# A change to a kernel

A Trainium2 kernel in raw Bass. Each change is traced through the code before it is run; then its result is given, and at the end why.

## The inputs

From the reference program:

~~~python
kernel_name = 'mk_flamingo_gated_d1_seqx_r4_3f2243'
~~~

The reference program's inputs, by name, type and shape:

~~~text
x: float32 [8, 112, 512]
ctx_2048: float32 [8, 375, 512]
g_xattn: float32 [1]
g_ffn: float32 [1]
L0_xattn_ln_w: float32 [512]
L0_xattn_ln_b: float32 [512]
L0_xattn_wq: float32 [2048, 512]
L0_xattn_wq_scale: float32 []
L0_xattn_q_in_scale: float32 [512]
L0_xattn_wqx: float32 [2048, 512]
L0_xattn_wqx_scale: float32 []
L0_xattn_qx_in_scale: float32 [512]
L0_xattn_wk: float32 [1024, 512]
L0_xattn_wk_scale: float32 []
L0_xattn_k_in_scale: float32 [512]
L0_xattn_wv: float32 [1024, 512]
L0_xattn_wv_scale: float32 []
L0_xattn_v_in_scale: float32 [512]
L0_xattn_w_kv_x: float32 [2048, 512]
L0_xattn_qln_w: float32 [128]
L0_xattn_qln_b: float32 [128]
L0_xattn_kln_w: float32 [128]
L0_xattn_kln_b: float32 [128]
L0_xattn_qxln_w: float32 [128]
L0_xattn_qxln_b: float32 [128]
L0_xattn_kxln_w: float32 [128]
L0_xattn_kxln_b: float32 [128]
L0_xattn_wproj: float32 [512, 4096]
L0_xattn_proj_w_scale: float32 []
L0_xattn_proj_in_scale: float32 []
L0_xattn_proj_smooth: float32 [4096]
L0_ffn_Wr: float32 [512, 8]
L0_ffn_Wg: float32 [8, 512, 512]
L0_ffn_Wu: float32 [8, 512, 512]
L0_ffn_Wd: float32 [8, 512, 512]
~~~

## The kernel

This version passes the check below. Parts that the changes do not touch are left out, as marked.

~~~python
from contextlib import ExitStack
import concourse.bass as bass
from concourse import mybir
F32 = mybir.dt.float32
F32R = mybir.dt.float32r
BF16 = mybir.dt.bfloat16
U16 = mybir.dt.uint16
U32 = mybir.dt.uint32
ALU = mybir.AluOpType
ACT = mybir.ActivationFunctionType
AX = mybir.AxisListType.X
P = 128
B, T, D = 8, 112, 512
TC, NC = 375, 3
CT = TC // NC
KB = D // P
NH, G, HD = 16, 8, 128
HPG = NH // G
GP = 4
HP = NH // GP
NT = B * T
EX, FF = 8, 512
FB = FF // P
HALF = NT // 2
TJ = NT // P
GROUP = ((0, 4), (4, TJ))
TI = 2 * TJ + EX - 1
# ... lines 28 to 31 left out
CQ, CQX, CK, CKX, CVX, CV = 0, 512, 1024, 1280, 1536, 1792
WC = 2048
USED = ((CQ, CQX), (CQX, CK), (CK, CKX), (CV, WC), (CKX, CV))
# ... lines 35 to 39 left out
def transformer_block(nc, x, ctxT, vecs, scalars, smooth, w_in, wproj, Wr, Wg, Wu, Wd, out):
    catd = nc.dram_tensor("cat_scratch", (GP * B, P, 8 * T), BF16)
    cat_w = catd.ap() if hasattr(catd, "ap") else catd
    normed = nc.dram_tensor("normed_rows", (NT, D), F32).ap()
    with ExitStack() as top:
# ... lines 45 to 54 left out
        ident = sb(top, "ident", [P, P])
# ... lines 56 to 61 left out
        with ExitStack() as c:
            xq = sb(c, "xq", [P, 4, KB, NT], BF16)
# ... lines 64 to 67 left out
            attention(nc, c, sb, ps, sem, x, vecs, scalars, smooth, ctxT, wproj, cat_w, vec, scal, gate,
                      proj_scale, ident, mhalf, epst, xq, smi, weights, shared, wp_load, cat_load, results)
        with ExitStack() as c:
            projected_experts(nc, c, sb, ps, sem, x, wproj, cat_w, (Wg, Wu, Wd), Wr, ident, mhalf, proj_scale,
                              gate, shared, wp_load, cat_load, results, normed, out)
class CentredWeights:
# ... lines 74 to 84 left out
    def means(self, v, g, k):
        mean = self.mean[:, bass.ds(k, 1), :].rearrange("p a b -> p (a b)")
# ... lines 87 to 89 left out
        v.tensor_reduce(mean, self.raw[:, bass.ds(k, 1), 0:LNC].rearrange("p a (h d) -> p (a h) d", d=HD),
                        AX, ALU.add).then_inc(self.sum, 1)
        v.wait_ge(self.sum, 4 * g + k + 1)
        v.tensor_tensor(mean, mean, self.wmul[:, bass.ds(k, 1), :].rearrange("p a b -> p (a b)"),
                        ALU.mult).then_inc(self.mu, 1)
    def centre(self, act, g, k, part):
# ... lines 96 to 98 left out
        block_k = bass.ds(k, 1)
        for h in range(4 * part, 4 * part + 4):
            cols = self.raw[:, block_k, h * HD:(h + 1) * HD].rearrange("p a b -> p (a b)")
            mean = self.mean[:, block_k, h:h + 1].rearrange("p a b -> p (a b)")
            if h < CKX // HD:
                n = 0 if h < CQX // HD else 1 if h < CK // HD else 2
                act.activation(cols, cols, ACT.Identity, bias=mean, scale=self.wsc[:, n, block_k])
            else:
                act.activation(cols, cols, ACT.Identity, bias=mean)
        if part == 2:
            cols = self.raw[:, block_k, CV:WC].rearrange("p a b -> p (a b)")
            act.activation(cols, cols, ACT.Copy, scale=self.wsc[:, 3, block_k]).then_inc(self.cen, 1)
class SplitWeights:
    def __init__(self, c, sb, sem):
        self.raw = [sb(c, f"raw_{n}", [P, KB, FF]) for n in "gud"]
        self.hi = [sb(c, f"hi_{n}", [P, 2 * KB, FF], F32R) for n in "gud"]
        self.lo = [sb(c, f"lo_{n}", [P, 2 * KB, FF], F32R) for n in "gud"]
# ... lines 116 to 122 left out
    def slot(self, half, e, n):
        at = (e + 1) % 2 * KB
        return flat(half[n][:, at:at + KB, :])
    def low(self, v, e, n):
        v.wait_ge(self.h_done[n], e + 1)
        v.tensor_tensor(self.slot(self.lo, e, n), flat(self.raw[n][:, :, :]),
                        self.slot(self.hi, e, n).bitcast(F32), ALU.subtract).then_inc(self.l_done[n], 1)
class Results:
# ... lines 131 to 138 left out
    def exponents(self, v, t):
# ... lines 140 to 146 left out
        v.tensor_scalar(e[:, :].bitcast(U16), e[:, :].bitcast(U16), TINY, UP, ALU.max, ALU.add).then_inc(self.rnd, 1)
    def rounded(self, v, t):
        v.wait_ge(self.rnd, 3 * t + 2)
        y = self.y[t % 2]
        v.tensor_tensor(y[:, :], y[:, :], self.e[:, :], ALU.add).then_inc(self.rnd, 1)
# ... lines 152 to 157 left out
def normed_rows(shared):
    return shared[:, KB * WC - TJ * D:].rearrange("p (j d) -> p j d", j=TJ)
def normed_channels(shared):
    return shared[:, 0:KB * NT].rearrange("p (k n) -> p k n", k=KB)
def flat(ap):
    return ap.rearrange("p a b -> p (a b)")
def cat_tile(shared):
    return shared[:, 4 * D:4 * D + B * 4 * T].bitcast(BF16).rearrange("p (b n) -> p b n", b=B)
# ... lines 166 to 189 left out
def attention(nc, c, sb, ps, sem, x, vecs, scalars, smooth, ctxT, wproj, catd, vec, scal, gate,
              proj_scale, ident, mhalf, epst, xq, smi, weights, shared, wp_load, cat_load, results):
# ... lines 192 to 217 left out
    at = HP * TC
    valx = work[:, at:at + 2 * NC * 256].rearrange("p (a k n) -> p a k n", a=2, k=NC)
    at += 2 * NC * 256
    pcrossT = work[:, at:at + NC * HP * T].rearrange("p (k h t) -> p k h t", k=NC, h=HP)
    xs = work[:, 0:TJ * D].rearrange("p (j d) -> p j d", j=TJ)
# ... lines 223 to 234 left out
    bank = ps(c, "bank", [P, 8, 512])
    p_proj = bank[:, 0:2, :]
    p_tr = bank[:, 2:4, :]
    p_self = bank[:, 4, :]
    p_cross = bank[:, 5:7, :]
    p_out = bank[:, 7, :]
    pt = bank[:, :, :].rearrange("p (k a) n -> p k (a n)", k=KB)
# ... lines 242 to 255 left out
    y_done = sem(c, "y_done")
# ... lines 257 to 300 left out
    def own_columns(eng, k):
        eng.wait_ge(weights.mu, k + 1)
        for n, (lo, hi) in enumerate(USED[:3]):
            heads = w_raw[:, k, lo:hi].rearrange("p (h d) -> p h d", d=HD)
            mean = weights.mean[:, k, lo // HD:hi // HD].unsqueeze(2).to_broadcast([P, (hi - lo) // HD, HD])
            eng.scalar_tensor_tensor(out=heads, in0=heads, scalar=weights.wsc[:, n, k:k + 1], in1=mean,
                                     op0=ALU.mult, op1=ALU.add)
        cols = w_raw[:, k, CV:WC]
        eng.tensor_scalar(cols, cols, weights.wsc[:, 3, k:k + 1], None, ALU.mult).then_inc(w_cen, 1)
    def split_low(eng, n):
        lo, hi = USED[n]
        return eng.tensor_tensor(w_lo[:, :, lo:hi], w_raw[:, :, lo:hi], w_hi[:, :, lo:hi].bitcast(F32), ALU.subtract)
    @block.sync
    def _(sp):
# ... lines 315 to 325 left out
        tokens = x.rearrange("b t d -> (b t) d")
        sp.dma_start(xs[:, 0, :], tokens[0:P, :]).then_inc(x_in[0], 16)
# ... lines 328 to 330 left out
        for j in range(1, TJ):
            sp.dma_start(xs[:, j, :], tokens[j * P:(j + 1) * P, :]).then_inc(x_in[j], 16)
# ... lines 333 to 338 left out
        for gp in range(GP):
# ... lines 340 to 347 left out
            else:
# ... lines 349 to 351 left out
                for n in range(4):
                    sp.dma_start(shared[:, n * D:(n + 1) * D], wproj[0, n]).then_inc(wp_load[n], 16)
# ... lines 354 to 361 left out
    def _(pool):
        pool.sem_inc(cl_done, 3)
        pool.memset(ident[:, :], 0.0).then_inc(pool_self, 1)
# ... lines 365 to 367 left out
        pool.affine_select(out=ident[:, :], in_=ident[:, :], compare_op=ALU.not_equal, fill=1.0,
                           base=0, pattern=[[-1, P]], channel_multiplier=1).then_inc(const_done, 1)
        for j in range(TJ):
            one = slice(j, j + 1)
# ... lines 372 to 377 left out
        def rstd(s, j):
            rows, lo, hi = STAT[j]
# ... lines 380 to 383 left out
            pool.tensor_tensor(va[0:rows, lo:hi], ss[0:rows, lo:hi], epst[0:rows, lo:hi],
                               ALU.add).then_inc(va_done, 1)
# ... lines 386 to 390 left out
            pool.tensor_tensor(rs[0:rows, lo:hi], va[0:rows, lo:hi], mhalf[0:rows, lo:hi],
# ... lines 392 to 421 left out
    def _(act):
# ... lines 423 to 428 left out
        def w_high(g, n, change):
# ... lines 430 to 436 left out
            lo, hi = USED[n]
            act.activation(w_hi[:, :, lo:hi], w_raw[:, :, lo:hi], ACT.Copy).then_inc(wh_done[n], 1)
        def c_high(s, k):
            act.wait_ge(c_in_done[k], 16 * (lin(s) + 1))
            act.wait_ge(pj_rdy, pj_no(before(s), 3 + k))
            act.activation(flat(c_hi[:, k, :, :]), flat(c_raw[:, k, :, :]), ACT.Copy).then_inc(ch_done, 1)
        def squares(s, j, n):
# ... lines 444 to 449 left out
            act.activation(sq[:, j % 2, 0:n], p_proj[:, j % 2, 0:n], ACT.Square,
                           scale=float(HD) ** -0.5).then_inc(pj_done, 1)
        def summed_squares(s, j):
            act.wait_ge(va_done, st_no(before(s), j))
            act.wait_ge(pj_done, pj_no(s, j) - 1)
            rows, lo, hi = STAT[j]
            kept = sqx if j >= 3 else sq[:, j % 2, :]
            for h in range(hi - lo):
                part = slice(h * HD, (h + 1) * HD)
                last = act.activation(kept[0:rows, part], p_proj[0:rows, j % 2, part], ACT.Square,
                                      scale=float(HD) ** -0.5, accum_out=ss[0:rows, lo + h:lo + h + 1])
            last.then_inc(pj_done, 1)
        def take(s, j):
            bank, par = p_proj[:, j % 2, :], s[1] % 2
# ... lines 464 to 468 left out
            if j < 2:
                act.activation((nq, nqx)[j][:, :], bank, ACT.Copy)
                squares(s, j, 512)
            elif j == 2:
                act.wait_ge(ou_rdy, 2 * lin(s))
                own = act.activation(val[0:T, par, :], bank[0:T, 256:512], ACT.Copy)
                if has_tile(s):
                    act.activation(nk[:, :], bank[:, 0:256], ACT.Copy)
# ... lines 477 to 479 left out
            else:
                act.activation(nkx[0:CT, j - 3, :], bank[0:CT, 0:256], ACT.Copy)
                act.activation(valx[0:CT, par, j - 3, :], bank[0:CT, 256:512], ACT.Copy)
                summed_squares(s, j)
        def turned(t, n):
# ... lines 485 to 491 left out
            if n >= 3:
                act.activation(kxT[:, n - 3, :], turn_bank(n)[:, 0:TC], ACT.Identity, bias=b,
                               scale=w).then_inc(t_done, 1)
# ... lines 495 to 499 left out
            act.activation(dst[:, u % 2, :, T - own:T], src[:, :, 0:own], ACT.Identity, bias=b, scale=w)
            act.activation(dst[:, 1 - u % 2, :, 0:P - own], src[:, :, own:P], ACT.Identity, bias=b,
                           scale=w).then_inc(t_done, 1)
# ... lines 503 to 516 left out
        def scaled_inputs(k):
            for n in range(4):
                last = act.activation(xq[:, n, k, :], pt[:, k, 0:NT], ACT.Identity, bias=xof[:, n, k:k + 1],
                                      scale=xsc[:, n, k:k + 1])
            last.then_inc(y_done, 1)
# ... lines 522 to 592 left out
        for j in range(TJ):
            act.wait_ge(rstd_done, j + 1)
            act.activation(xs[:, j, :], xs[:, j, :], ACT.Identity, bias=shift[:, j:j + 1],
                           scale=root[:, j:j + 1]).then_inc(normed, 1)
# ... lines 597 to 599 left out
    def _(pe):
# ... lines 601 to 605 left out
        def of_tokens(out, n, rows, lo, w, g, *blocks):
            if g is not None:
                for block in blocks: pe.wait_ge(wh_done[block], g + 1)
            for i in range(2 * KB):
# ... lines 610 to 612 left out
                m = pe.matmul(out, xqs[:, n, k, 0:rows], (w_hi, w_lo)[i // KB][:, k, lo:lo + w],
                              start=(i == 0), stop=(i == 2 * KB - 1))
            return m
        def project(s, j, g=None):
            pe.wait_ge(pj_done, pj_no(s, j) - (1 if j == 0 and s == (0, 1) else 2))
            bank = p_proj[:, j % 2, :]
            if j == 0 or not has_tile(s):
                pe.wait_ge(xqs_done, lin(s) + 1)
            if s == FIRST and j == 3:
                pe.wait_ge(y_done, 1)
            if j < 2:
                m = of_tokens(bank, j, P, (CQ, CQX)[j], 512, g, j)
            elif j == 2:
                if has_tile(s):
                    of_tokens(bank[:, 0:256], 2, P, CK, 256, g, 2)
                m = of_tokens(bank[0:T, 256:512], 3, T, CV, 256, g, 3)
            else:
# ... lines 630 to 632 left out
                for i in range(3 * KB):
# ... lines 634 to 637 left out
                    m = pe.matmul(bank[0:CT, :], a[:, ch, k, :], w[:, k, CKX:CV],
# ... lines 639 to 651 left out
        def turn(t, n):
            pe.wait_ge(ln_done, st_no(t, (0, 1, 2, 5, 5)[n]))
            bank_free(t, n)
            if n < 3:
                src = (nq, nqx, nk)[n]
                for h in range((4, 4, 2)[n]):
                    m = pe.transpose(turn_bank(n)[:, h * P:(h + 1) * P], src[:, h * P:(h + 1) * P], ident[:, :])
            else:
                for k in range(NC):
                    m = pe.transpose(turn_bank(n)[:, k * CT:(k + 1) * CT],
                                     nkx[0:CT, k, (n - 3) * P:(n - 2) * P], ident[0:CT, 0:CT])
# ... lines 663 to 677 left out
        def turn_self(t):
            pe.wait_ge(ns_done, lin(t) + 2)
            bank_free(t, 5)
            for h in range(HP):
                m = pe.transpose(p_tr[0:T, 0, h * T:(h + 1) * T], pself[0:T, h, :], ident[0:T, 0:T])
            m.then_inc(tr_rdy, 1)
        def turn_cross(t, h):
            pe.wait_ge(nx_done, 4 * (lin(t) + 1) + h + 1)
            bank_free(t, 6 + h)
            for k in range(NC):
                m = pe.transpose(p_tr[0:CT, 1 - h % 2, k * T:(k + 1) * T], pcross[0:T, h, k * CT:(k + 1) * CT],
                                 ident[0:T, 0:T])
# ... lines 690 to 765 left out
        for j in range(TJ):
            pe.wait_ge(normed, j + 1)
            for k in range(KB):
                m = pe.transpose(pt[:, k, j * P:(j + 1) * P], xs[:, j, k * P:(k + 1) * P], ident[:, :])
# ... lines 770 to 772 left out
    def _(v):
# ... lines 774 to 780 left out
        CH = 3
        def smooth_of(g):
            v.wait_ge(ya_done, 2 * B * g + 2)
            v.tensor_copy(smg[:, :], smi[:, bass.ds(g, 1), :].rearrange("p a b -> p (a b)"))
# ... lines 785 to 787 left out
        def w_low_half(g, n, half):
            v.wait_ge(wh_done[n], g + 1)
            (lo, hi), ks = USED[n], slice(2 * half, 2 * half + 2)
            last = v.tensor_tensor(w_lo[:, ks, lo:hi], w_raw[:, ks, lo:hi], w_hi[:, ks, lo:hi].bitcast(F32),
# ... lines 792 to 799 left out
        def statistics(j):
# ... lines 801 to 806 left out
            v.tensor_scalar(mv[:, j, 1:2], mv[:, j, 1:2], 1.0 + EPS, EPS * EPS, ALU.mult,
                            ALU.add).then_inc(stat_done, 1)
# ... lines 809 to 816 left out
        def other_columns():
# ... lines 818 to 820 left out
            link(v.tensor_reduce(mean, heads, AX, ALU.add))
            link(v.tensor_scalar(mean, mean, -1.0 / HD, None, ALU.mult))
            v.tensor_tensor(heads, heads, mean.unsqueeze(3).to_broadcast([P, KB, 2, HD]), ALU.add).then_inc(wx_cen, 1)
        def scales_of_weights():
# ... lines 825 to 829 left out
            for n, (lo, hi) in enumerate(((0, 4), (4, 8), (8, 10))):
                last = v.tensor_scalar(wmul[:, :, lo:hi], wsc[:, n, :].unsqueeze(2).to_broadcast([P, KB, hi - lo]),
# ... lines 832 to 841 left out
        def own_means(k):
            mean = weights.mean[:, k, 0:CKX // HD]
            v.wait_ge(weights.in_done[k], 32)
            v.tensor_reduce(mean, w_raw[:, k, 0:CKX].rearrange("p (h d) -> p h d", d=HD),
                            AX, ALU.add).then_inc(weights.sum, 1)
            v.wait_ge(weights.sum, k + 1)
            v.tensor_tensor(mean, mean, weights.wmul[:, k, 0:CKX // HD], ALU.mult).then_inc(weights.mu, 1)
        def rounding(u, half, first, last):
            y = xq[:, :, 2 * half:2 * half + 2, u * P:(u + 1) * P]
            e = re[:, :, :, :]
            v.wait_ge(y_done, 2 * half + 2)
            for n in range(first, last + 1):
# ... lines 854 to 856 left out
                elif n == 1:
                    ins = v.tensor_scalar(e.bitcast(U16), e.bitcast(U16), TINY, UP, ALU.max, ALU.add)
                else:
                    ins = v.tensor_tensor(y, y, e, (ALU.add, ALU.subtract)[n - 2])
# ... lines 861 to 872 left out
        def sums(s, j):
            rows, lo, hi = STAT[j]
# ... lines 875 to 877 left out
            v.tensor_reduce(ss[0:rows, lo:hi],
                            sq[0:rows, j % 2, 0:(hi - lo) * HD].rearrange("p (h d) -> p h d", d=HD),
                            AX, ALU.add).then_inc(rd_done, 1)
        def scale(s, j):
            rows, lo, hi = STAT[j]
# ... lines 883 to 885 left out
            v.tensor_tensor(buf, buf, rs[0:rows, lo:hi].unsqueeze(2).to_broadcast([rows, hi - lo, HD]),
# ... lines 887 to 928 left out
        def last_step(s, t, g, change):
# ... lines 930 to 942 left out
            scale(s, 3)
# ... lines 944 to 949 left out
            scale(s, 4)
            if change == "keys":
                w_low_half(g, 1, 1)
                smoothed(t, 1)
                scale(s, 5)
                w_low(g, 2)
                w_low(g, 3)
            else:
                scale(s, 5)
                smoothed(t, 1)
        def step(s, t, g, change, k):
# ... lines 961 to 980 left out
            if A: scale(s, 0)
# ... lines 982 to 986 left out
            if A: scale(s, 1)
# ... lines 988 to 991 left out
            if A: scale(s, 2)
            if Q and not A: smoothed(t, 0)
            if A: inputs((s[0], s[1] + 1))
            if A: scale(s, 3)
            if spread: rounding(s[1] + 2, 1, 0, 1)
            if Q: smoothed(t, 1)
            if A: scale(s, 4)
            if change is None and g is not None and s[1] <= KB: weights.means(v, g, s[1] - 1)
            if change == "queries": w_low(g, 0)
            if A: scale(s, 5)
# ... lines 1002 to 1005 left out
            if change == "first":
                w_low(g, 4)
                own_means(3)
                for j in range(KB):
                    own_columns(v, j)
                rounding(0, 0, 0, 3)
                rounding(0, 1, 0, 3)
                inputs(s)
                for n in range(4):
                    w_low(g, n)
                rounding(1, 0, 0, 3)
                rounding(1, 1, 0, 3)
                inputs((s[0], s[1] + 1))
                constants()
                smooth_of(g)
                v.sem_inc(rd_done, 3)
                for j in (3, 4, 5, 0, 1, 2):
                    scale(s, j)
                rounding(2, 0, 0, 3)
                rounding(2, 1, 0, 3)
        for j in range(TJ):
            statistics(j)
        scales_of_inputs()
        scales_of_weights()
        other_columns()
        own_means(0)
        own_means(1)
        own_means(2)
        passes(v, step)
STAT = ((P, 0, 4), (P, 4, 8), (P, 8, 10), (CT, 10, 12), (CT, 12, 14), (CT, 14, 16))
def projected_experts(nc, c, sb, ps, sem, x, wproj, catd, W, Wr, ident, mhalf, proj_scale, gate,
                      shared, w_load, cat_load, results, normed, out):
    NB, LB = 8, 4
    N = 2 * NB
    M = N * GP // 2
    CH = 2 * TJ
    wr = sb(c, "wr", [P, KB, EX])
    x1 = sb(c, "x1", [P, TJ, D])
    ffn = SplitWeights(c, sb, sem)
    hi, lo, l_done = ffn.hi, ffn.lo, ffn.l_done
    w_raw = shared[:, 0:4 * D].rearrange("p (r d) -> p r d", r=4)
    odd = sb(c, "p_cat", [P, B * NB * T], BF16)
    cat = (cat_tile(shared), odd[:, :].rearrange("p (b n) -> p b n", b=B))
    xs = normed_rows(shared)
    xT = normed_channels(shared)
    st = sb(c, "st1", [P, TJ, 6])
    mv = sb(c, "mv1", [P, TJ, 2])
    rstd = sb(c, "rstd1", [P, TJ])
    shift = sb(c, "shift", [P, TJ])
    acc = ps(c, "p_acc", [P, TJ, D])
# ... lines 1056 to 1061 stand in the diff
    pr = sb(c, "pr", [P, TJ, EX])
    m1 = sb(c, "m1", [P, TJ])
    idx = sb(c, "idx", [P, TJ, EX], U32)
    idf = sb(c, "idf", [P, TJ, 2])
    one_hot = sb(c, "one_hot", [P, 2, TJ, EX])
    chosen = sb(c, "chosen", [P, TJ, EX], BF16)
    full = sb(c, "full", [P, EX, TJ])
    n_tiles = sb(c, "n_tiles", [P, EX])
    upto = sb(c, "upto", [P, EX, EX])
    ends = sb(c, "ends", [P, EX + 1])
    of_tile = sb(c, "of_tile", [P, TI])
    tab = sb(c, "tab", [P, TI + EX], U32)
    place = sb(c, "place", [P, TJ, EX])
    picked = sb(c, "picked", [P, 2, TJ, EX])
    slot_f = sb(c, "slot_f", [P, CH])
    slot = sb(c, "slot", [P, CH], U32)
    lane = sb(c, "lane", [P, CH], U32)
    tile = sb(c, "tile", [P, CH], U32)
    lane_f = sb(c, "lane_f", [P, CH], BF16)
    tile_f = sb(c, "tile_f", [P, CH])
    g_rest = sb(c, "g_rest", [P, 3, CH])
    g_part = sb(c, "g_part", [P, 3, CH], BF16)
    blk = sb(c, "blk", [P, 2, TI])
    row = sb(c, "row", [P, TI])
    of_row = sb(c, "of_row", [P, 2, TI], U32)
    gate_of = sb(c, "gate_of", [P, 2, TI])
    expert_no = sb(c, "expert_no", [P, EX])
    tile_no = sb(c, "tile_no", [P, TI])
    lane_no = sb(c, "lane_no", [P, P])
    lane_bf = sb(c, "lane_bf", [P, P], BF16)
    block_row = sb(c, "block_row", [P, TJ])
    block_no = sb(c, "block_no", [P, 2, TJ])
    part_no = sb(c, "part_no", [P, 1])
    le = sb(c, "le", [P, EX, EX])
    tri = sb(c, "tri", [P, P])
    tri_bf = sb(c, "tri_bf", [P, P], BF16)
    ones_bf = sb(c, "ones_bf", [P, P], BF16)
    minus = sb(c, "minus", [P, P], F32R)
    def in_odd(at, n, dt):
        return odd[:, at:at + n] if dt is BF16 else odd[:, at:at + 2 * n].bitcast(dt)
    y = in_odd(0, 2 * D, F32).rearrange("p (r d) -> p r d", r=2)
    lane_hot = in_odd(4 * D, CH * P, BF16).rearrange("p (n l) -> p n l", n=CH)
    at = 4 * D + CH * P
    tile_hot = in_odd(at, CH * TI, F32).rearrange("p (n i) -> p n i", n=CH)
    at += 2 * CH * TI
    where = in_odd(at, CH * 2 * TI, BF16).rearrange("p (n a i) -> p n a i", n=CH, a=2)
    at += CH * 2 * TI
    share = in_odd(at, CH * 3 * TI, BF16).rearrange("p (n a i) -> p n a i", n=CH, a=3)
    at += CH * 3 * TI
    past = in_odd(at, TI * EX, F32).rearrange("p (i e) -> p i e", i=TI)
    xr = shared[:, 0:3 * D].rearrange("p (r d) -> p r d", r=3)
    xh = sb(c, "xh", [P, 2, D], F32R)
    xl = sb(c, "xl", [P, 2, D], F32R)
    sg, up_out, hf = (results.held[:, 2 * k * FF:2 * (k + 1) * FF].bitcast(F32) for k in range(3))
# ... lines 1116 to 1121 stand in the diff
    wr_in = sem(c, "wr_in")
    hi_done = sem(c, "ph_done")
    lo_done = sem(c, "pl_done")
    cr_done = sem(c, "cr_done")
    mm_done = sem(c, "pm_done")
    acc_done = sem(c, "acc_done")
    x1_done = sem(c, "x1_done")
    bn_done = sem(c, "bn_done")
    ag_done = sem(c, "ag_done")
    stat_done = sem(c, "stat_done1")
    rstd_pow = sem(c, "rstd_pow")
    rstd_done = sem(c, "rstd_done1")
    norm_done = sem(c, "norm_done1")
    tr_done = sem(c, "tr_done1")
    xT_done = sem(c, "xT_done")
    lg_rdy = sem(c, "lg_rdy")
    normed_kept = sem(c, "normed_kept")
    out_kept = sem(c, "out_kept")
    const_done = sem(c, "const_done2")
    pool_self = sem(c, "pool_self2")
    top_cen = sem(c, "top_cen")
    ex_done = sem(c, "lg_exp")
    chosen_done = sem(c, "chosen_done")
    rank_rdy = sem(c, "rank_rdy")
    tab_done = sem(c, "tab_done")
    hot_done = sem(c, "hot_done")
    where_rdy = sem(c, "where_rdy")
    row_done = sem(c, "row_done")
    share_done = sem(c, "share_done")
    share_rdy = sem(c, "share_rdy")
    gate_done = sem(c, "gate_done")
    dve = sem(c, "dve_chain2")
    xr_in = [sem(c, f"xr_in{r}") for r in range(3)]
    tx_rdy = sem(c, "tx_rdy")
    xh_done = sem(c, "xh_done")
    sx_rdy = sem(c, "sx_rdy2")
    xl_done = sem(c, "xl_done")
    g_rdy = sem(c, "g_rdy")
    u_rdy = sem(c, "u_rdy")
    sg_done = sem(c, "sg_done")
    up_done = sem(c, "up_done")
    hf_done = sem(c, "hf_done")
    th_rdy = sem(c, "th_rdy")
    hh_done = sem(c, "hh_done")
    sh_rdy = sem(c, "sh_rdy")
    hl_done = sem(c, "hl_done")
    dn_rdy = sem(c, "dn_rdy")
    y_done = sem(c, "y_done2")
    added = sem(c, "added")
    block = c.enter_context(nc.Block())
    tokens = out.rearrange("b t d -> (b t) d")
    @block.sync
    def _(sp):
# ... lines 1175 to 1201 left out
        out_b = tokens.rearrange("(j p) d -> p j d", p=P)
# ... lines 1203 to 1211 left out
    def _(pool):
# ... lines 1213 to 1226 left out
        pool.memset(ones_bf[:, :], 1.0).then_inc(pool_self, 1)
        pool.memset(ends[:, 0:1], 0.0).then_inc(pool_self, 1)
        pool.wait_ge(pool_self, 10)
        pool.affine_select(out=le[:, :, :], in_=le[:, :, :], compare_op=ALU.is_ge, fill=0.0, base=0,
                           pattern=[[1, EX], [-1, EX]], channel_multiplier=0).then_inc(pool_self, 1)
        pool.affine_select(out=tri[:, :], in_=tri[:, :], compare_op=ALU.is_gt, fill=0.0, base=0,
                           pattern=[[1, P]], channel_multiplier=-1).then_inc(pool_self, 1)
        pool.memset(block_row[:, 0:1], -1.0).then_inc(const_done, 1)
        pool.wait_ge(pool_self, 12)
        pool.tensor_scalar(minus[:, :], ident[:, :], -1.0, None, ALU.mult).then_inc(const_done, 1)
        pool.tensor_copy(tri_bf[:, :], tri[:, :]).then_inc(const_done, 1)
        pool.tensor_copy(lane_bf[:, :], lane_no[:, :]).then_inc(const_done, 1)
        for j in range(TJ):
            one = slice(j, j + 1)
            pool.wait_ge(stat_done, j + 1)
            pool.tensor_tensor(rstd[:, one], mv[:, j, 1:2], mhalf[:, 0:1], ALU.pow).then_inc(rstd_pow, 1)
            pool.wait_ge(rstd_pow, j + 1)
            pool.tensor_tensor(shift[:, one], mv[:, j, 0:1], rstd[:, one], ALU.mult).then_inc(rstd_done, 1)
        def gather(i):
            if i >= 3:
                pool.wait_ge(tx_rdy, i - 2)
            pool.indirect_dma_start(
                out=xr[:, i % 3, :], out_offset=None, in_=normed[:, :],
                in_offset=bass.IndirectOffsetOnAxis(ap=of_row[:, 0, i:i + 1], axis=0)).then_inc(xr_in[i % 3], 16)
        def product(i):
            pool.wait_ge(sg_done, i + 1)
            pool.wait_ge(up_done, i + 1)
            if i >= 1:
                pool.wait_ge(th_rdy, i)
            pool.tensor_tensor(hf[:, :], sg[:, :], up_out[:, :], ALU.mult).then_inc(hf_done, 1)
        def add(i):
            pool.wait_ge(y_done, i + 1)
            if i >= 1:
                pool.wait_ge(added, 16 * i)
            pool.indirect_dma_start(
                out=tokens[:, :], out_offset=bass.IndirectOffsetOnAxis(ap=of_row[:, 1, i:i + 1], axis=0),
                in_=y[:, i % 2, :], in_offset=None, bounds_check=NT - 1, oob_is_err=False,
                compute_op=ALU.add).then_inc(added, 16)
        pool.wait_ge(normed_kept, 32)
        pool.wait_ge(row_done, 1)
        for i in range(3):
            gather(i)
        pool.wait_ge(row_done, 2)
        pool.wait_ge(out_kept, 32)
        for i in range(TI):
            product(i)
            if i >= 1:
# ... lines 1274 to 1281 stand in the diff
            act.wait_ge(w_load[m % 4], 16 * (m // 4 + 1))
            if m >= 8:
                act.wait_ge(mm_done, m - 7)
            act.activation(w_half(hi, m), w_raw[:, m % 4, :], ACT.Copy).then_inc(hi_done, 1)
        def first_expert_high(n):
            act.wait_ge(ffn.load[n], 16)
            act.activation(ffn.slot(hi, 0, n), flat(ffn.raw[n][:, :, :]), ACT.Copy).then_inc(ffn.h_done[n], 1)
        for m in range(M):
            weights_high(m)
            if m in (18, 20, 22):
                first_expert_high((m - 18) // 2)
        def rows_normed(j):
            act.wait_ge(rstd_done, j + 1)
            act.activation(xs[:, j, :], x1[:, j, :], ACT.Identity, bias=shift[:, j:j + 1],
                           scale=rstd[:, j:j + 1]).then_inc(norm_done, 1)
        def channels(j):
            act.wait_ge(tr_done, j + 1)
            act.activation(xT[:, :, j * P:(j + 1) * P], acc[:, j, :].rearrange("p (k t) -> p k t", k=KB),
                           ACT.Copy).then_inc(xT_done, 1)
        act.wait_ge(lo_done, M)
        rows_normed(0)
        rows_normed(1)
        for j in range(TJ - 3):
            channels(j)
            rows_normed(j + 2)
        channels(TJ - 3)
        rows_normed(TJ - 1)
        channels(TJ - 2)
        channels(TJ - 1)
        act.wait_ge(top_cen, 1)
        act.activation(pr[:, :, :], pr[:, :, :], ACT.Exp).then_inc(ex_done, 1)
        def rows_high(i):
            act.wait_ge(tx_rdy, i + 1)
            if i >= 2:
                act.wait_ge(u_rdy, i - 1)
            act.activation(xh[:, i % 2, :], p_x[:, :], ACT.Copy).then_inc(xh_done, 1)
        def rows_low(i):
            act.wait_ge(sx_rdy, i + 1)
            act.activation(xl[:, i % 2, :], p_x[:, :], ACT.Copy).then_inc(xl_done, 1)
        def gated(i):
            act.wait_ge(g_rdy, i + 1)
            if i >= 1:
                act.wait_ge(hf_done, i)
            act.activation(sg[:, :], pg[:, :], ACT.Silu).then_inc(sg_done, 1)
        def upward(i):
            act.wait_ge(u_rdy, i + 1)
            if i >= 1:
                act.wait_ge(hf_done, i)
            act.activation(up_out[:, :], pu[:, :], ACT.Copy).then_inc(up_done, 1)
        def inner_high(i):
# ... lines 1332 to 1350 stand in the diff
            gated(i)
            if i >= 1:
                inner_low(i - 1)
            upward(i)
# ... lines 1355 to 1364 stand in the diff
        def ready(m):
            pe.wait_ge(hi_done, m + 1)
            pe.wait_ge(lo_done, m + 1)
            pe.wait_ge(cr_done, m + 1)
        def block_of(m, j):
            for part, half in enumerate((hi, lo)):
                mm = pe.matmul(acc[:, j, :], catr(m)[:, j * P:(j + 1) * P], w_half(half, m),
                               start=(m == 0 and part == 0), stop=(m == M - 1 and part == 1),
                               skip_group_check=True)
            return mm
        for m in range(M - LB):
            ready(m)
            for j in range(TJ):
                mm = block_of(m, j)
            mm.then_inc(mm_done, 1)
        def last_blocks(j):
            for m in range(M - LB, M):
                if j == 0:
                    ready(m)
                mm = block_of(m, j)
            mm.then_inc(acc_done, 1)
        def turn_normed(j):
            pe.wait_ge(norm_done, j + 1)
            for k in range(KB):
                t = pe.transpose(acc[:, j, k * P:(k + 1) * P], xs[:, j, k * P:(k + 1) * P], ident[:, :])
            t.then_inc(tr_done, 1)
        def logits(j):
            pe.wait_ge(xT_done, j + 1)
            for k in range(KB):
                mm = pe.matmul(acc[:, j, 0:EX], xT[:, k, j * P:(j + 1) * P], wr[:, k, :],
                               start=(k == 0), stop=(k == KB - 1))
            mm.then_inc(lg_rdy, 1)
        pe.wait_ge(wr_in, 16)
        last_blocks(0)
        last_blocks(1)
        for j in range(2, TJ):
            last_blocks(j)
            if j >= 3:
                logits(j - 3)
            turn_normed(j - 2)
        turn_normed(TJ - 2)
        logits(TJ - 3)
        turn_normed(TJ - 1)
        logits(TJ - 2)
        logits(TJ - 1)
        pe.wait_ge(const_done, 4)
        pe.wait_ge(chosen_done, TJ - 1)
        last = TJ - 1
        ranks = p_rank[:, 0:TJ * EX].rearrange("p (j e) -> p j e", e=EX)
        for j in range(last):
            pe.matmul(p_count[:, 0:EX], ones_bf[:, :], chosen[:, j, :], start=(j == 0), stop=False)
        pe.matmul(ranks[:, 0:last, :], tri_bf[:, :], chosen[:, 0:last, :], start=True, stop=False,
                  skip_group_check=True)
        for j in range(last - 1):
            pe.matmul(ranks[:, j + 1:last, :], ones_bf[:, :],
                      chosen[:, j, :].unsqueeze(1).to_broadcast([P, last - 1 - j, EX]),
                      start=False, stop=(j == last - 2), skip_group_check=True)
        for j in range(last):
            pe.matmul(ranks[:, last, :], ones_bf[:, :], chosen[:, j, :], start=(j == 0), stop=False,
                      skip_group_check=True)
        pe.wait_ge(chosen_done, TJ)
        pe.matmul(p_count[:, 0:EX], ones_bf[:, :], chosen[:, last, :], start=False, stop=True)
        pe.matmul(ranks[:, last, :], tri_bf[:, :], chosen[:, last, :], start=False, stop=True,
                  skip_group_check=True).then_inc(rank_rdy, 1)
        pe.wait_ge(hot_done, 1)
        for n in range(CH):
            mm = pe.matmul(p_where, lane_hot[:, n, :], flat(where[:, n, :, :]), start=(n == 0), stop=(n == CH - 1))
        mm.then_inc(where_rdy, 1)
        def gates_to_rows():
            pe.wait_ge(share_done, 1)
            for n in range(CH):
                mm = pe.matmul(p_share, lane_hot[:, n, :], flat(share[:, n, :, :]), start=(n == 0),
                               stop=(n == CH - 1))
            mm.then_inc(share_rdy, 1)
        def turn_rows(i):
            pe.wait_ge(xr_in[i % 3], 16 * (i // 3 + 1))
            if i >= 1:
                pe.wait_ge(xl_done, i)
            for k in range(KB):
                mm = pe.matmul(p_x[:, k * P:(k + 1) * P], xr[:, i % 3, k * P:(k + 1) * P], ident[:, :],
                               start=(k == 0), stop=False, is_transpose=True, skip_group_check=True)
            mm.then_inc(tx_rdy, 1)
        def rest_of_rows(i):
            pe.wait_ge(xh_done, i + 1)
            pe.matmul(p_x[:, :], minus[:, :], xh[:, i % 2, :], start=False, stop=True,
                      skip_group_check=True).then_inc(sx_rdy, 1)
        def turn_inner(i):
# ... lines 1452 to 1465 stand in the diff
                    a, w = ((a_hi, hi), (a_hi, lo), (a_lo, hi))[m]
                    mm = pe.matmul(bank[:, :], a[:, k * P:(k + 1) * P],
                                   w[n][:, bass.ds(at + k, 1), :].rearrange("p a f -> p (a f)"),
                                   start=(k == 0 and m == 0), stop=(k == KB - 1 and m == 2))
            return mm
        def weights_of(i):
            split = pe.value_load(tab[0:1, i:i + 1], min_val=1, max_val=EX)
            return pe.snap((split & 1) * KB, min_val=0, max_val=KB), split
        at, split = {}, {}
        pe.wait_ge(tab_done, 1)
        at[0], split[0] = weights_of(0)
        turn_rows(0)
        rest_of_rows(0)
        for i in range(TI):
            pe.wait_ge(xl_done, i + 1)
            pe.wait_ge(l_done[0], split[i])
            if i >= 1:
                pe.wait_ge(sg_done, i)
            products(pg, xh[:, i % 2, :], xl[:, i % 2, :], 0, at[i], range(KB)).then_inc(g_rdy, 1)
            if i == 0:
                gates_to_rows()
            if i >= 1:
                rest_of_inner(i - 1)
                pe.wait_ge(up_done, i)
            pe.wait_ge(l_done[1], split[i])
            products(pu, xh[:, i % 2, :], xl[:, i % 2, :], 1, at[i], range(KB)).then_inc(u_rdy, 1)
            pe.wait_ge(l_done[2], split.pop(i))
            if i + 1 < TI:
                turn_rows(i + 1)
            if i >= 1:
                pe.wait_ge(hl_done, i)
                if i >= 2:
                    pe.wait_ge(y_done, i - 1)
                products(pd, hh[:, :], hl[:, :], 2, at[i - 1], (0, 1))
            if i + 1 < TI:
                rest_of_rows(i + 1)
                at[i + 1], split[i + 1] = weights_of(i + 1)
            if i >= 1:
# ... lines 1504 to 1512 stand in the diff
        def link(ins):
            count[0] += 1
            ins.then_inc(dve, 1)
            v.wait_ge(dve, count[0])
        def weights_low(m):
            r = m // NB % 2
            v.wait_ge(cat_load[r], 16 * (m // N + 1))
            if m >= 4:
                v.wait_ge(mm_done, m - 3)
            v.tensor_scalar(catr(m).rearrange("p (b t) -> p b t", b=B),
                          cat[r][:, :, m % NB * T:(m % NB + 1) * T], FP8_MAX, -FP8_MAX,
                            ALU.min, ALU.max).then_inc(cr_done, 1)
            v.wait_ge(hi_done, m + 1)
            v.tensor_tensor(w_half(lo, m), w_raw[:, m % 4, :], w_half(hi, m).bitcast(F32),
                            ALU.subtract).then_inc(lo_done, 1)
        for m in range(M):
            if m in (2, 4):
                results.exponents(v, GP * B - 2 + (m - 2) // 2)
                results.rounded(v, GP * B - 2 + (m - 2) // 2)
            weights_low(m)
            if m in (19, 21, 23):
                ffn.low(v, 0, (m - 19) // 2)
        def residual(j):
            v.wait_ge(acc_done, j + 1)
            v.scalar_tensor_tensor(out=x1[:, j, :], in0=acc[:, j, :], scalar=proj_scale[:, 0:1],
                                   in1=x1[:, j, :], op0=ALU.mult, op1=ALU.add).then_inc(x1_done, 1)
            v.wait_ge(x1_done, j + 1)
            v.bn_stats(st[:, j, :], x1[:, j, :]).then_inc(bn_done, 1)
            v.wait_ge(bn_done, j + 1)
            v.bn_aggr(mv[:, j, :], st[:, j, :]).then_inc(ag_done, 1)
            v.wait_ge(ag_done, j + 1)
            v.tensor_scalar(mv[:, j, 0:1], mv[:, j, 0:1], -1.0, None, ALU.mult)
            v.tensor_scalar(mv[:, j, 1:2], mv[:, j, 1:2], EPS, None, ALU.add).then_inc(stat_done, 1)
        def route(j):
            v.wait_ge(lg_rdy, j + 1)
            lp = acc[:, j, 0:EX]
            link(v.max(top[:, j, :], lp))
            link(v.max_index(idx[:, j, :], top[:, j, :], lp))
            link(v.tensor_copy(idf[:, j, :], idx[:, j, 0:2]))
            link(v.tensor_tensor(one_hot[:, :, j, :], expert_no[:, :].unsqueeze(1).to_broadcast([P, 2, EX]),
                                 idf[:, j, :].unsqueeze(2).to_broadcast([P, 2, EX]), ALU.is_equal))
            v.tensor_tensor(chosen[:, j, :], one_hot[:, 0, j, :], one_hot[:, 1, j, :],
                            ALU.add).then_inc(chosen_done, 1)
        def centre_logits():
            v.tensor_tensor(pr[:, :, :], top[:, :, :], top[:, :, 0:1].to_broadcast([P, TJ, EX]),
                            ALU.subtract).then_inc(top_cen, 1)
        def slots():
# ... lines 1560 to 1562 left out
            link(v.tensor_reduce(n_tiles[:, :], full[:, :, :], AX, ALU.add))
            link(v.tensor_tensor(upto[:, :, :], n_tiles[:, :].unsqueeze(1).to_broadcast([P, EX, EX]),
                                 le[:, :, :], ALU.mult))
            link(v.tensor_reduce(ends[:, 1:], upto[:, :, :], AX, ALU.add))
            ranks = p_rank[:, 0:TJ * EX].rearrange("p (b e) -> p b e", e=EX)
            link(v.scalar_tensor_tensor(out=place[:, :, :],
                                        in0=ends[:, 0:EX].unsqueeze(1).to_broadcast([P, TJ, EX]),
                                        scalar=float(P), in1=ranks, op0=ALU.mult, op1=ALU.add))
# ... lines 1571 to 1573 left out
            link(v.tensor_reduce(slot_f[:, :], picked[:, :, :, :].rearrange("p r j e -> p (r j) e"), AX, ALU.add))
# ... lines 1575 to 1588 left out
        def rows():
            v.wait_ge(where_rdy, 1)
            link(v.tensor_scalar(blk[:, 0, :], p_where[:, TI:], float(P), -float(P), ALU.mult, ALU.add))
            link(v.scalar_tensor_tensor(out=row[:, :], in0=blk[:, 0, :], scalar=0.0, in1=p_where[:, 0:TI],
                                        op0=ALU.max, op1=ALU.add))
            v.tensor_copy(of_row[:, 0, :], row[:, :]).then_inc(row_done, 1)
            link(v.tensor_scalar(blk[:, 1, :], blk[:, 0, :], 0.0, 2.0 * NT, ALU.is_lt, ALU.mult))
            link(v.tensor_tensor(row[:, :], row[:, :], blk[:, 1, :], ALU.add))
            v.tensor_copy(of_row[:, 1, :], row[:, :]).then_inc(row_done, 1)
        def tiles():
            link(v.tensor_tensor(past, ends[:, 1:].unsqueeze(1).to_broadcast([P, TI, EX]),
                                 tile_no[:, :].unsqueeze(2).to_broadcast([P, TI, EX]), ALU.is_le))
            link(v.tensor_reduce(of_tile[:, :], past, AX, ALU.add))
            link(v.tensor_scalar(of_tile[:, :], of_tile[:, :], EX - 1.0, 1.0, ALU.min, ALU.add))
            v.tensor_copy(tab[:, 0:TI], of_tile[:, :])
            v.tensor_copy(tab[:, TI:], ends[:, 1:]).then_inc(tab_done, 1)
        def gates():
            v.wait_ge(ex_done, 1)
            link(v.tensor_reduce(m1[:, :], pr[:, :, :], AX, ALU.add))
# ... lines 1608 to 1610 left out
            link(v.tensor_tensor(m1[:, :], pr[:, :, 0], pr[:, :, 1], ALU.add))
# ... lines 1612 to 1624 left out
        def gates_of_rows():
            v.wait_ge(share_rdy, 1)
            link(v.tensor_copy(gate_of[:, 1, :], p_share[:, 0:TI]))
            link(v.tensor_tensor(gate_of[:, 1, :], gate_of[:, 1, :], p_share[:, TI:2 * TI], ALU.add))
            v.tensor_tensor(gate_of[:, 0, :], gate_of[:, 1, :], p_share[:, 2 * TI:], ALU.add).then_inc(gate_done, 1)
        def split(e, n, done):
            v.wait_ge(ffn.load[n], 16 * (e + 1))
            if done is not None:
                v.wait_ge((g_rdy, u_rdy, dn_rdy)[n], done)
            v.tensor_copy(ffn.slot(hi, e, n), flat(ffn.raw[n][:, :, :])).then_inc(ffn.h_done[n], 1)
# ... lines 1635 to 1660 left out
def kernel(**inputs):
# ... lines 1662 to 1668 left out
    vecs = np.concatenate(
        [channels(a[L + n]) for n in ("ln_w", "ln_b", "q_in_scale", "qx_in_scale", "k_in_scale", "v_in_scale")]
        + [a[L + n].reshape(P, 1) for n in ("qln_w", "qln_b", "kln_w", "kln_b",
                                            "qxln_w", "qxln_b", "kxln_w", "kxln_b")], axis=1)
# ... lines 1673 to 1678 left out
    w_in = np.concatenate([w.reshape(GP, n, KB, P).transpose(0, 3, 2, 1) for w, n in parts], axis=3)
    order = (1, 2, 0, 3)
    wproj = a[L + "wproj"].T.reshape(2, GP, 2, HPG, P, D).transpose(*order, 4, 5).reshape(GP, 8, P, D)
# ... lines 1682 to 1694 left out
    o = nc.dram_tensor("out_0", (B, T, D), F32, kind="ExternalOutput").ap()
# ... lines 1696 to 1698 left out
~~~

## The check

Each version is built for the chip and then run in the instruction-level simulator with its race detector on. The run must end, and the outputs must be finite and agree with the reference within bounds. A version can fail by a data race, a semaphore race, a deadlock, NaN or inf, wrong values, a read of memory that it has not written, or a refusal by the build. The simulator fills memory that was never written with NaN and refuses most reads of bytes that still belong to an earlier tile.

## Change 1, to the kernel above

~~~diff
--- before.py
+++ after.py
@@ -1056,6 +1056,10 @@
     p_row = ps(c, "p_row", [P, 512])
     def w_half(half, m):
         return half[m // KB % 2][:, m % KB, :]
+    def inner_banks(i):
+        if i < TI - 1:
+            return ((p_h, slice(0, FF)),)
+        return ((p_h, slice(0, FF // 2)), (p_x, slice(FF // 2, FF)))
     def catr(m):
         return flat((hi, lo)[m // 2 % 2][2][:, 0:KB, :])[:, m % 2 * NT:(m % 2 + 1) * NT]
     top = sb(c, "top", [P, TJ, EX])
@@ -1116,6 +1120,7 @@
     hh = sb(c, "hh", [P, D], F32R)
     hl = sb(c, "hl", [P, D], F32R)
     p_count, p_rank, pg, pu, pd, p_x, p_h = (acc[:, j, :] for j in range(TJ))
+    OUT_BANKS = ((pg, slice(0, D // 2)), (pd, slice(D // 2, D)))
     p_where = p_row[:, 0:2 * TI]
     p_share = p_row[:, 64:64 + 3 * TI]
     x_in = sem(c, "x_in_p")
@@ -1274,8 +1279,14 @@
                 add(i - 1)
             if i + 3 < TI:
                 gather(i + 3)
-        add(TI - 1)
-        pool.wait_ge(added, 16 * TI)
+        pool.wait_ge(added, 16 * (TI - 1))
+        for n, (bank, cols) in enumerate(OUT_BANKS):
+            pool.wait_ge(y_done, TI + n)
+            pool.indirect_dma_start(
+                out=tokens[:, :], out_offset=bass.IndirectOffsetOnAxis(ap=of_row[:, 1, TI - 1:TI], axis=0),
+                in_=y[:, (TI - 1) % 2, cols], in_offset=None, bounds_check=NT - 1, oob_is_err=False,
+                element_offset=n * (D // 2), compute_op=ALU.add).then_inc(added, 16)
+        pool.wait_ge(added, 16 * (TI + 1))
     @block.scalar
     def _(act):
         def weights_high(m):
@@ -1332,19 +1343,27 @@
             act.wait_ge(th_rdy, i + 1)
             if i >= 1:
                 act.wait_ge(dn_rdy, i)
-            act.activation(hh[:, :], p_h[:, :], ACT.Copy).then_inc(hh_done, 1)
+            for bank, cols in inner_banks(i):
+                act.activation(hh[:, cols], bank[:, cols], ACT.Copy).then_inc(hh_done, 1)
         def inner_low(i):
-            act.wait_ge(sh_rdy, i + 1)
-            if i >= 1:
-                act.wait_ge(dn_rdy, i)
-            act.activation(hl[:, :], p_h[:, :], ACT.Copy).then_inc(hl_done, 1)
+            for n, (bank, cols) in enumerate(inner_banks(i)):
+                act.wait_ge(sh_rdy, i + 1 + n)
+                if i >= 1:
+                    act.wait_ge(dn_rdy, i)
+                act.activation(hl[:, cols], bank[:, cols], ACT.Copy).then_inc(hl_done, 1)
         def result(i):
             act.wait_ge(dn_rdy, i + 1)
             if i == 0:
                 act.wait_ge(gate_done, 1)
             if i >= 2:
                 act.wait_ge(added, 16 * (i - 1))
-            act.activation(y[:, i % 2, :], pd[:, :], ACT.Copy, scale=gate_of[:, 0, i:i + 1]).then_inc(y_done, 1)
+            if i < TI - 1:
+                act.activation(y[:, i % 2, :], pd[:, :], ACT.Copy, scale=gate_of[:, 0, i:i + 1]).then_inc(y_done, 1)
+                return
+            for n, (bank, cols) in enumerate(OUT_BANKS):
+                act.wait_ge(dn_rdy, TI + n)
+                act.activation(y[:, i % 2, cols], bank[:, cols], ACT.Copy,
+                               scale=gate_of[:, 0, i:i + 1]).then_inc(y_done, 1)
         rows_high(0)
         rows_low(0)
         for i in range(TI):
@@ -1355,10 +1374,11 @@
             if i + 1 < TI:
                 rows_high(i + 1)
                 rows_low(i + 1)
-            if i >= 1:
+            if 1 <= i < TI - 1:
                 result(i - 1)
             inner_high(i)
         inner_low(TI - 1)
+        result(TI - 2)
         result(TI - 1)
     @block.tensor
     def _(pe):
@@ -1452,14 +1472,18 @@
             pe.wait_ge(hf_done, i + 1)
             if i >= 1:
                 pe.wait_ge(hl_done, i)
+            banks = inner_banks(i)
             for k in range(FB):
-                mm = pe.matmul(p_h[:, k * P:(k + 1) * P], hf[:, k * P:(k + 1) * P], ident[:, :],
-                               start=(k == 0), stop=False, is_transpose=True, skip_group_check=True)
+                bank = banks[k * len(banks) // FB][0]
+                mm = pe.matmul(bank[:, k * P:(k + 1) * P], hf[:, k * P:(k + 1) * P], ident[:, :],
+                               start=(k * len(banks) % FB == 0), stop=False, is_transpose=True,
+                               skip_group_check=True)
             mm.then_inc(th_rdy, 1)
         def rest_of_inner(i):
-            pe.wait_ge(hh_done, i + 1)
-            pe.matmul(p_h[:, :], minus[:, :], hh[:, :], start=False, stop=True,
-                      skip_group_check=True).then_inc(sh_rdy, 1)
+            for n, (bank, cols) in enumerate(inner_banks(i)):
+                pe.wait_ge(hh_done, i + 1 + n)
+                pe.matmul(bank[:, cols], minus[:, :], hh[:, cols], start=False, stop=True,
+                          skip_group_check=True).then_inc(sh_rdy, 1)
         def products(bank, a_hi, a_lo, n, at, ks):
             for k in ks:
                 for m in range(3):
@@ -1504,9 +1528,15 @@
                 products(pd, hh[:, :], hl[:, :], 2, at.pop(i - 1), (2, 3)).then_inc(dn_rdy, 1)
             turn_inner(i)
         rest_of_inner(TI - 1)
-        pe.wait_ge(hl_done, TI)
-        pe.wait_ge(y_done, TI - 1)
-        products(pd, hh[:, :], hl[:, :], 2, at.pop(TI - 1), range(FB)).then_inc(dn_rdy, 1)
+        pe.wait_ge(hl_done, TI + 1)
+        for bank, cols in OUT_BANKS:
+            for k in range(FB):
+                for m in range(3):
+                    a, w = ((hh, hi), (hh, lo), (hl, hi))[m]
+                    mm = pe.matmul(bank[:, cols], a[:, k * P:(k + 1) * P],
+                                   w[2][:, bass.ds(at[TI - 1] + k, 1), cols].rearrange("p a f -> p (a f)"),
+                                   start=(k == 0 and m == 0), stop=(k == FB - 1 and m == 2))
+            mm.then_inc(dn_rdy, 1)
     @block.vector
     def _(v):
         count = [0]
~~~

### Trace

1. The diff, hunk by hunk, with TI = 2·7 + 8 − 1 = 21, so the last row tile is i = 20.
 - `inner_banks(i)`: one bank, `p_h`, for i < 20. For i = 20 it is `p_h` columns 0:256 and `p_x` columns 256:512.
 - `OUT_BANKS`: `pg` columns 0:256 and `pd` columns 256:512.
 - Pool tail: `add(20)` becomes two accumulating scatters of 256 columns. Semaphores are `y_done` and `added`, with a final wait of 16·22 = 352.
 - ACT `inner_high`/`inner_low`/`result`: halves at i = 20, with extra `hh_done`, `hl_done` and `y_done` increments.
 - ACT loop: `result(19)` moves from before `inner_high(20)` to after `inner_low(20)`.
 - PE `turn_inner`/`rest_of_inner`: loop over the banks.
 - PE tail: the `hl_done` wait becomes 22, `pe.wait_ge(y_done, TI - 1)` goes, and the last down products go to `pg` and then `pd`, each ending in a `dn_rdy` increment.

2. Names and shapes. `inner_banks` uses `p_h` and `p_x`, which are assigned later in the same function, but it is called only inside the engine blocks. `at[TI - 1]` is set in trip 19 by `at[i + 1], split[i + 1] = weights_of(i + 1)`, and trip 20 pops only `at.pop(19)`. The key 20 is therefore still present. The matmuls have 256 moving columns and a 256-column fp32 output, inside one 2 KiB bank.

3. Transposes at i = 20. `len(banks)` is 2, so k = 0..3 picks banks 0, 0, 1, 1. `start=(k * len(banks) % FB == 0)` gives 0, 2, 0, 2 against FB = 4, so start is true at k = 0 and k = 2, the first write to each bank. For one bank the values are 0, 1, 2, 3, and only k = 0 starts. The Trainium skill's PSUM page says a starting matmul clears the written bits of the whole bank. Each start here precedes the other writes of its group, so the later `start=False` subtraction accumulates as intended.

4. Is `p_x` free when `turn_inner(20)` writes its upper half? Its last reader is `rows_low(20)`, which raises `xl_done` to 21. PE waits `xl_done` ≥ 21 at the top of trip 20, and there is no `turn_rows(21)`. For `p_h`, the last reader is `inner_low(19)`, and `pe.wait_ge(hl_done, i)` demands 20. Both are ordered.

5. Counts for the inner halves. After trip 19, `hh_done` is 20. `inner_high(20)` raises it to 21 and 22, and `rest_of_inner(20)` waits 21 and then 22. `sh_rdy` goes to 21 and 22, and `inner_low(20)` waits 21 and then 22. `hl_done` reaches 22, the value of `pe.wait_ge(hl_done, TI + 1)`. In the meantime PE may write `p_h` while ACT reads `p_x`, which are different banks. `hh` and `hl` are overwritten only after `dn_rdy` ≥ 20, when the products of tile 19 are done.

6. Does moving `result(19)` make a cycle? It needs `dn_rdy` ≥ 20, raised in PE trip 20 before `turn_inner(20)`, and `added` ≥ 16·18, from `add(17)` in Pool trip 18. `add(19)` in Pool trip 20 waits `y_done` ≥ 20 after `product(20)`, and the ACT work that `product(20)` needs precedes `inner_high(20)`. PE and ACT then go on through `hf_done`, `th_rdy` and `hh_done` without needing `add(19)`. No cycle appears.

7. Pool tail. `added` ≥ 320 covers `add(19)`. The first half waits `y_done` ≥ 21 and the second ≥ 22. `result(20)` issues both on ACT after `result(19)`, so 20, 21 and 22 come in that order. The two scatters write token columns 0:256 and 256:512 (`element_offset=n * (D // 2)`), disjoint in DRAM. Only the total 352 is awaited while both are in flight. Slot `y[:, 0, :]` was last read by `add(18)`, and `result(20)` waits `added` ≥ 16·19.

8. Is `pg` free for the first half of the last products? Its last reader is `gated(20)`, which raises `sg_done` to 21. `product(20)` waits for that before `hf_done` reaches 21, and `turn_inner(20)` waits `hf_done` ≥ 21. PE's writes to `pg` come later still, so this chain closes.

9. Is `pd` free for the second half? Its previous content is tile 19, finished by `products(pd, hh[:, :], hl[:, :], 2, at.pop(i - 1), (2, 3)).then_inc(dn_rdy, 1)` in trip 20. Its reader is `result(19)`: `act.activation(y[:, i % 2, :], pd[:, :], ACT.Copy, ...)`, over all 512 columns, which raises `y_done` to 20.
 The PE waits after that are `hf_done` 21, `hl_done` 20, `hh_done` 21 and 22, and `hl_done` 22. The largest `y_done` value PE has waited for is 19, from `pe.wait_ge(y_done, i - 1)` in trip 20. The removed line carried exactly the wait for 20.

10. Could `hl_done` ≥ 22 stand in for it? In the former ACT order, `result(19)` came before `inner_high(20)` and `inner_low(20)`. The new order is `inner_high(20)`, `inner_low(20)`, `result(19)`, `result(20)`. The increment to 22 is on `inner_low(20)`, which comes before `result(19)`, so it says nothing about that read.
 Once `hl_done` is 22, PE issues twelve matmuls into `pg` and then, with no wait between, twelve into `pd` columns 256:512, the first with start true. ACT is free to be in `result(19)` then. The twelve `pg` matmuls only supply a delay.

11. Could another semaphore order the pair? `result(19)`'s completion feeds only `y_done`, which Pool and no later PE instruction waits on. `added` is not waited on by PE. There is no edge from ACT's read of `pd` to PE's write. The PSUM page states that a TensorE write and a ScalarE access to one bank and quadrant at once is a collision and is not arbitrated. It also tells authors to guard PSUM by semaphore. This is an unordered read and write of the same bytes.

12. Remaining place: `dn_rdy` now reaches 21 after the first output half. The vector engine's `split(e, n, done)` may wait on it, but the lines that choose `done` are left out, so nothing is rested on it. `result(20)` waits 21 for `pg` and 22 for `pd`, matching the PE order.

13. Weighing. Counts, starts, shapes and scatters hold. The fault found is `result(19)` reading `pd` with no ordering against the last tile's write into `pd`. The missing edge exists on every schedule, so a detector that follows semaphores should report it even where the delay would keep the values right. The forecast is a data race on the `pd` bank.

Verdict before the run: it fails with a data race (chance of passing: 5 in 100).

### Result

The version failed with a data race.

~~~text
PsumBankConflict: PSUM bank conflict (core 0): PE WRITE(p_acc) and the earlier Activation READ(p_acc) both use PSUM bank 4, partitions 0-31, and nothing orders them: the earlier instruction is Activation instruction #1573 and engine PE is only synchronized with Activation instructions through #1572.
Prior Instruction I-14069 : ACT Activation wait:S[added]>=288 out=[dt.float32@p_cat_set+512:[[3584, 128], [1, 512]]] in=[dt.float32@p_acc_set+2048:[[3584, 128], [1, 512]], 0, dt.float32@gate_of_set+19:[[42, 128], [1, 1]], 0] func=ActivationFunctionType.Copy  update:S[y_done2]++1
Current Instruction I-17752 :  PE Matmult out=[dt.float32@p_acc_set+2304:[[3584, 128], [1, 256]]] in=[dt.float32r@hi_d_set:R[PE_tmp_17750][[4096, 128], [1, 256]], dt.float32r@hh_set:[[512, 128], [1, 128]]] start_tensor_calc=True stop_tensor_calc=False tile_size=(128, 128) tile_position=(0, 0) 
~~~

## Trying a fix

Steps 9 to 11 already found this. Activation #1573 is `result(19)`: added>=288 is 16·18, and p_acc offset 2048 is `pd`, bank 4. PE writes at 2304, `pd` column 256. Its knowledge stops at #1572, the second half of `inner_low(20)`. The second output half needs `y_done` 20.

~~~diff
--- before.py
+++ after.py
@@ -1530,5 +1530,6 @@
         rest_of_inner(TI - 1)
         pe.wait_ge(hl_done, TI + 1)
-        for bank, cols in OUT_BANKS:
+        for n, (bank, cols) in enumerate(OUT_BANKS):
+            pe.wait_ge(y_done, TI - 2 + n)
             for k in range(FB):
                 for m in range(3):
~~~

The waits are 19, already met in trip 20, and then 20, reached only by `result(19)`, so the `pd` read precedes its overwrite. `result(19)` needs `dn_rdy` 20 and `added` 288, both supplied without the tail products, so no cycle forms. Later `y_done` increments follow on the same engine. The remaining risk is a fault hidden so far, mainly in how the check treats the two offset scatters in flight together. Chance of passing: 87 in 100.

The patched version passed the check.

The pass confirms that the wait for `y_done` 20 orders the `pd` read before the second output half; the patched version was not run on a chip. It cures the fault. The two offset scatters, named as the remaining risk, raised no report. The patch gives up overlap between `result(19)` and the second half only, since the `pg` half waits for 19, already met in trip 20. The changed ACT order stays.

## Why change 1 failed

The deciding rule is the Trainium skill's PSUM page: accesses by two engines to one bank and quadrant need a semaphore, and the hardware does not arbitrate. Before the change, `pe.wait_ge(y_done, TI - 1)` protected the bank. The two accesses can collide on hardware, and that page says a colliding read mostly gets wrong data. Whether twelve `pg` matmuls would usually hide it is not run.

The trace in hindsight. Steps 9 and 10 decided it, and both hold: PE's `y_done` waits stop at 19, and `hl_done` 22 comes from an instruction ahead of `result(19)`. The counts recompute: 16·22 = 352, 16·20 = 320, 4·3 = 12 matmuls per half. Step 12 left the vector engine's use of `dn_rdy` open because its lines are left out. The patched version keeps those increments and passed, which supports it for the simulated run only. That pass likewise supports steps 3 to 8 on starts, `p_x`, counts, the moved result, scatters and `pg`.

To carry over. When a change removes a wait before an engine reuses a PSUM bank, or moves that bank's reader later on another engine, check that some remaining wait is raised by the reader itself or by an instruction ordered after it.
